# Scatter of edge records into the slot tables: completion semaphores per slot split by run parity, with the waits moved one run back

A Trainium2 kernel in raw Bass, reviewed for correctness before it was run.

## The reference

~~~python
import numpy as np
import jax
import jax.numpy as jnp
def _softmax(x, axis=-1):
    return jax.nn.softmax(x, axis=axis)
def _gelu(x):
    return jax.nn.gelu(x, approximate=True)
def _silu(x):
    return jax.nn.silu(x)
def _sigmoid(x):
    return jax.nn.sigmoid(x)
def _layernorm(x, axis=-1, eps=1e-05):
    m = jnp.mean(x, axis=axis, keepdims=True)
    v = jnp.var(x, axis=axis, keepdims=True)
    return (x - m) / jnp.sqrt(v + eps)
def _scatter_add(tgt, idx, src, axis=0):
    return tgt.at[idx].add(src)
def _segment_sum(src, seg, n):
    return jax.ops.segment_sum(src, seg, n)
kernel_name = 'mk_gnn_resnorm_d4_gnn_r8_49c298'
def setup_inputs(seed: int=0):
    np.random.seed(seed)
    _w = jnp.asarray
    def _rec_inputs():
        import jax
        import jax.numpy as jnp
        _gk = jax.random.key(seed)
        x = -0.0005121 + 1.001 * jax.random.normal(jax.random.fold_in(_gk, 1), (12500, 32), jnp.float32)
        _s = jax.random.randint(jax.random.fold_in(_gk, 2), (200000,), 0, 12500, jnp.int32)
        _d = jax.random.randint(jax.random.fold_in(_gk, 3), (200000,), 0, 12500, jnp.int32)
        _loop = jnp.arange(12500, dtype=jnp.int32)
        src = jnp.concatenate([_s, _d, _loop])
        dst = jnp.concatenate([_d, _s, _loop])
        _o = jnp.argsort(dst, stable=True)
        src = src[_o]
        dst = dst[_o]
        edge_attr_32 = -8.16379e-05 + 0.999858 * jax.random.normal(jax.random.fold_in(_gk, 12), (412500, 32), jnp.float32)
        edge_weight = jax.random.uniform(jax.random.fold_in(_gk, 14), (412500,), jnp.float32, 0.0, 1)
        return (x, src, dst, edge_attr_32, edge_weight)
    x, src, dst, edge_attr_32, edge_weight = _rec_inputs()
    def _L0_gnn_setup():
        import jax, jax.numpy as jnp
        import numpy as np
        N_NODES = 12500
        N_EDGES = 200000
        D_FEAT = 32
        key = jax.random.key(seed)
        k1, k2, k3 = jax.random.split(key, 3)
        features = jax.random.normal(k1, (N_NODES, D_FEAT), dtype=jnp.float32)
        src = jax.random.randint(k2, (N_EDGES,), 0, N_NODES, dtype=jnp.int64)
        dst = jax.random.randint(k3, (N_EDGES,), 0, N_NODES, dtype=jnp.int64)
        return {'features': features, 'src': src, 'dst': dst}
    _L0_gnn_all = _L0_gnn_setup()
    _L0_gnn_in = {k: v for k, v in _L0_gnn_all.items() if k in ()}
    del _L0_gnn_all
    def _L1_gnn_setup():
        import jax, jax.numpy as jnp
        import numpy as np
        N_NODES = 12500
        N_EDGES = 400000
        D = 32
        N_LAYERS = 5
        def _gine_layer(x, edge_attr, src, dst, eps_l, W1_l, b1_l, W2_l, b2_l, n_nodes):
            msg = jax.nn.relu(x[src] + edge_attr)
            agg = jax.ops.segment_sum(msg, dst, num_segments=n_nodes)
            h = (1.0 + eps_l) * x + agg
            h = jax.nn.relu(h @ W1_l.T + b1_l)
            return h @ W2_l.T + b2_l
        key = jax.random.key(seed)
        ks = jax.random.split(key, 8)
        x = jax.random.normal(ks[0], (N_NODES, D), dtype=jnp.float32)
        edge_attr = jax.random.normal(ks[1], (N_EDGES, D), dtype=jnp.float32)
        edge_index = jax.random.randint(ks[2], (2, N_EDGES), 0, N_NODES, dtype=jnp.int64)
        eps = jnp.zeros((N_LAYERS,), dtype=jnp.float32)
        scale = 1.0 / np.sqrt(D)
        W1 = jax.random.normal(ks[3], (N_LAYERS, D, D), dtype=jnp.float32) * scale
        b1 = jax.random.normal(ks[4], (N_LAYERS, D), dtype=jnp.float32) * scale
        W2 = jax.random.normal(ks[5], (N_LAYERS, D, D), dtype=jnp.float32) * scale
        b2 = jax.random.normal(ks[6], (N_LAYERS, D), dtype=jnp.float32) * scale
        return {'x': x, 'edge_attr': edge_attr, 'eps': eps, 'W1': W1, 'b1': b1, 'W2': W2, 'b2': b2, 'edge_index': edge_index}
    _L1_gnn_all = _L1_gnn_setup()
    _L1_gnn_in = {k: v for k, v in _L1_gnn_all.items() if k in ('eps', 'W1', 'b1', 'W2', 'b2')}
    del _L1_gnn_all
    def _L2_gnn_setup():
        import jax, jax.numpy as jnp
        import numpy as np
        N_NODES = 12500
        N_EDGES = 200000
        F_IN = 32
        F_OUT = 32
        key = jax.random.key(seed)
        kx, kr, kc, kv, kw = jax.random.split(key, 5)
        x = jax.random.normal(kx, (N_NODES, F_IN), dtype=jnp.float32)
        rows = jnp.sort(jax.random.randint(kr, (N_EDGES,), 0, N_NODES, dtype=jnp.int64))
        cols = jax.random.randint(kc, (N_EDGES,), 0, N_NODES, dtype=jnp.int64)
        vals = jax.random.uniform(kv, (N_EDGES,), dtype=jnp.float32)
        weight = jax.random.normal(kw, (F_IN, F_OUT), dtype=jnp.float32) / np.sqrt(F_IN)
        return {'x': x, 'rows': rows, 'cols': cols, 'vals': vals, 'weight': weight}
    _L2_gnn_all = _L2_gnn_setup()
    _L2_gnn_in = {k: v for k, v in _L2_gnn_all.items() if k in ('weight',)}
    del _L2_gnn_all
    def _L3_gnn_setup():
        import jax, jax.numpy as jnp
        import numpy as np
        N_NODES = 12500
        N_EDGES = 250000
        C = 32
        key = jax.random.key(seed)
        k1, k2, k3, k4 = jax.random.split(key, 4)
        x = jax.random.normal(k1, (N_NODES, C), dtype=jnp.float32)
        edge_index = jax.random.randint(k2, (2, N_EDGES), 0, N_NODES, dtype=jnp.int64)
        initrange = 0.1
        w_src = jax.random.uniform(k3, (C,), dtype=jnp.float32, minval=-initrange, maxval=initrange)
        w_tgt = jax.random.uniform(k4, (C,), dtype=jnp.float32, minval=-initrange, maxval=initrange)
        gate_bias = jnp.zeros((1,), dtype=jnp.float32)
        return {'x': x, 'edge_index': edge_index, 'w_src': w_src, 'w_tgt': w_tgt, 'gate_bias': gate_bias}
    _L3_gnn_all = _L3_gnn_setup()
    _L3_gnn_in = {k: v for k, v in _L3_gnn_all.items() if k in ('w_src', 'w_tgt', 'gate_bias')}
    del _L3_gnn_all
    return {'x': x, 'src': src, 'dst': dst, 'edge_attr_32': edge_attr_32, 'edge_weight': edge_weight, 'L1_gnn_eps': _L1_gnn_in['eps'], 'L1_gnn_W1': _L1_gnn_in['W1'], 'L1_gnn_b1': _L1_gnn_in['b1'], 'L1_gnn_W2': _L1_gnn_in['W2'], 'L1_gnn_b2': _L1_gnn_in['b2'], 'L2_gnn_weight': _L2_gnn_in['weight'], 'L3_gnn_w_src': _L3_gnn_in['w_src'], 'L3_gnn_w_tgt': _L3_gnn_in['w_tgt'], 'L3_gnn_gate_bias': _L3_gnn_in['gate_bias']}
def reference(x, src, dst, edge_attr_32, edge_weight, L1_gnn_eps, L1_gnn_W1, L1_gnn_b1, L1_gnn_W2, L1_gnn_b2, L2_gnn_weight, L3_gnn_w_src, L3_gnn_w_tgt, L3_gnn_gate_bias):
    import jax
    import jax.numpy as jnp
    def _L0_gnn_ref(features, src, dst):
        import jax, jax.numpy as jnp
        import numpy as np
        N_NODES = 12500
        N_EDGES = 200000
        D_FEAT = 32
        messages = features[src]
        h = jax.ops.segment_sum(messages, dst, num_segments=N_NODES)
        return h
    def _L1_gnn_ref(x, edge_attr, eps, W1, b1, W2, b2, edge_index):
        import jax, jax.numpy as jnp
        import numpy as np
        N_NODES = 12500
        N_EDGES = 400000
        D = 32
        N_LAYERS = 5
        def _gine_layer(x, edge_attr, src, dst, eps_l, W1_l, b1_l, W2_l, b2_l, n_nodes):
            msg = jax.nn.relu(x[src] + edge_attr)
            agg = jax.ops.segment_sum(msg, dst, num_segments=n_nodes)
            h = (1.0 + eps_l) * x + agg
            h = jax.nn.relu(h @ W1_l.T + b1_l)
            return h @ W2_l.T + b2_l
        src = edge_index[0]
        dst = edge_index[1]
        n_nodes = x.shape[0]
        out = x
        for l in range(N_LAYERS):
            out = jax.nn.relu(_gine_layer(x, edge_attr, src, dst, eps[l], W1[l], b1[l], W2[l], b2[l], n_nodes))
        return out
    def _L2_gnn_ref(x, rows, cols, vals, weight):
        import jax, jax.numpy as jnp
        import numpy as np
        N_NODES = 12500
        N_EDGES = 200000
        F_IN = 32
        F_OUT = 32
        gathered = x[cols] * vals[:, None]
        z = jax.ops.segment_sum(gathered, rows, num_segments=x.shape[0])
        return z @ weight
    def _L3_gnn_ref(x, edge_index, w_src, w_tgt, gate_bias):
        import jax, jax.numpy as jnp
        import numpy as np
        N_NODES = 12500
        N_EDGES = 250000
        C = 32
        N = x.shape[0]
        src = edge_index[0]
        dst = edge_index[1]
        ones = jnp.ones(src.shape[0], dtype=x.dtype)
        deg = jax.ops.segment_sum(ones, src, num_segments=N)
        deg_inv_sqrt = jnp.where(deg > 0, deg ** (-0.5), 0.0)
        norm = deg_inv_sqrt[src] * deg_inv_sqrt[dst]
        x_j = x[src]
        x_i = x[dst]
        gate = jax.nn.sigmoid(x_j @ w_src + x_i @ w_tgt + gate_bias[0])
        msg = (norm * gate)[:, None] * x_j
        out = jax.ops.segment_sum(msg, dst, num_segments=N)
        return out
    edge_index = jnp.stack([src, dst])
    x = _layernorm(x + _L0_gnn_ref(x, src, dst), axis=-1)
    x = _layernorm(x + _L1_gnn_ref(x, edge_attr_32, L1_gnn_eps, L1_gnn_W1, L1_gnn_b1, L1_gnn_W2, L1_gnn_b2, edge_index), axis=-1)
    x = _layernorm(x + _L2_gnn_ref(x, src, dst, edge_weight, L2_gnn_weight), axis=-1)
    x = _layernorm(x + _L3_gnn_ref(x, edge_index, L3_gnn_w_src, L3_gnn_w_tgt, L3_gnn_gate_bias), axis=-1)
    return x
_drawn_inputs = setup_inputs
def setup_inputs(seed=0):
    import zlib
    import numpy as np
    out = dict(_drawn_inputs(seed))
    spreads = {'L1_gnn_eps': (0.0, 0.8)}
    factors = {'L1_gnn_b1': 8.0, 'L1_gnn_b2': 2.786, 'L3_gnn_w_src': 8.0, 'L3_gnn_w_tgt': 8.0}
    for name, (base, spread) in spreads.items():
        noise = np.random.default_rng([zlib.crc32(name.encode()), seed]).standard_normal(out[name].shape)
        drawn = base * np.exp(spread * noise) if base else spread * noise
        out[name] = jnp.asarray(drawn.astype(out[name].dtype))
    for name, factor in factors.items():
        out[name] = (out[name] * factor).astype(out[name].dtype)
    return out
~~~

## The kernel before

This version passed the check below.

Parts that the change does not touch are left out, as marked.

~~~python
from contextlib import ExitStack
import concourse.bass as bass
from concourse import mybir
F32 = mybir.dt.float32
BF16 = mybir.dt.bfloat16
I32 = mybir.dt.int32
ALU = mybir.AluOpType
ACT = mybir.ActivationFunctionType
X = mybir.AxisListType.X
P = 128
D = 32
G = 62
EC = P * G
HB = 98
NP = HB * P
BG = 14
BPC = HB // BG
SBG = 10
SBPC = -(-HB // SBG)
ROWS = P * HB
REC = D + 1
WIN = 256
YA = D + 1
BANK = 512
EPS = 1e-5
TILE = 125
QUAD = 4
FILLS = 16
RUN = 8
SPANS = ((0, 16), (16, 32), (32, 48), (48, 62))
BATCH = 8
class Chunk:
    def __init__(self, turn, slot):
        self.turn, self.slot = turn, slot
        self.number = 2 * turn + slot
class Block:
    layout = (BPC, BG)
    def __init__(self, turn, place):
        self.turn, self.place = turn, place
        self.per_chunk, self.n = self.layout
        self.per_turn = 2 * self.per_chunk
        self.number = self.per_turn * turn + place
        self.chunk = 2 * turn + place // self.per_chunk
        self.par = place // self.per_chunk
        self.b = place % self.per_chunk
        self.slot = place % 2
        self.h0 = self.n * self.b
        self.n = min(self.n, HB - self.h0)
        self.hs = slice(self.h0, self.h0 + self.n)
        self.across = slice(self.h0 * P, (self.h0 + self.n) * P)
    def ahead(self, k):
        past, place = divmod(self.place + k, self.per_turn)
        return type(self)(self.turn + past, place)
class SourceBlock(Block):
    layout = (SBPC, SBG)
def build_program(nc, x, src, dst, edge_attr, edge_weight, eps, w1, b1, w2, b2, w_lin, w_src, w_tgt,
                  gate_bias, out):
    N = x.shape[0]
    E = src.shape[0]
    L = eps.shape[0]
    NCH = -(-E // EC)
    TURNS = NCH // 2
    BLOCKS = NCH * BPC
    SBLOCKS = NCH * SBPC
    FULL = (NCH - 1) * EC
    LAST_P = (E - FULL) // G
    LAST_G = (E - FULL) % G
    NT = NP + 2 * P
    QUADS = E // (QUAD * TILE)
    TILES = QUAD * QUADS
    REST = N - (P - 1) * HB
    assert NCH % 2 == 0 and x.shape[1] == D and 0 < REST <= HB
    assert 96 <= LAST_P < P - 1 and LAST_G > 0 and E % (QUAD * TILE) == 0
    slot_dram = [nc.dram_tensor(f"slot_table{c}", (ROWS + EC, REC), F32, kind="Internal").ap() for c in range(NCH)]
    row_dram = nc.dram_tensor("row_table", (NCH, 2, HB, P), BF16, kind="Internal").ap()
    w_dram = nc.dram_tensor("slot_weight", (NCH, P, HB), F32, kind="Internal").ap()
    x2p_dram = nc.dram_tensor("x2_parts", (NT, 3 * D), BF16, kind="Internal").ap()
    bp_dram = nc.dram_tensor("target_parts", (NT, 4), BF16, kind="Internal").ap()
    t_dram = nc.dram_tensor("node_table", (NT, D), F32, kind="Internal").ap()
    y_dram = nc.dram_tensor("gated_table", (NT, D + 2), F32, kind="Internal").ap()
    z_dram = nc.dram_tensor("sum_table", (NT, REC), F32, kind="Internal").ap()
    with ExitStack() as ctx:
        def sb(name, shape, dt=F32, scope=ctx):
            return scope.enter_context(nc.sbuf_tensor(name, shape, dt))
        def sem(name):
            return ctx.enter_context(nc.semaphore(name))
        banks = ctx.enter_context(nc.psum_tensor("banks", [P, 8, BANK], F32))
# ... lines 88 to 103 left out
        idx_now = sb("idx_now", [P, 2, G], I32, early)
        recs = sb("recs", [P, 2, G, REC], F32, early)
        w_now = sb("w_now", [P, 2, G], F32, early)
        sort = ExitStack()
# ... lines 108 to 217 left out
        def far(bank, first, n):
            return banks[:, bank, first:first + n].bitcast(BF16).rearrange("p (h t) -> p h t", t=2)
        words_of = lambda tile: tile[:, :, :].rearrange("p h t -> p (h t)").bitcast(F32)
        far_h, far_r, far_lo, far_dl, far_d = (far(7, P, HB), far(7, 2 * P, P), far(7, 3 * P, G // 2),
                                               far(7, 3 * P + G // 2, G // 2), far(5, 0, WIN))
        groups = [range(h, min(h + 4, HB)) for h in range(0, HB, 4)]
        made, numbered, edges_in, x_in, cleared = (sem("made"), sem("numbered"), sem("edges_in"),
                                                   sem("x_in"), sem("cleared"))
        lows_made, lows_turned, base_made, base_spread, digits_made = (
            sem("lows_made"), sem("lows_turned"), sem("base_made"), sem("base_spread"), sem("digits_made"))
        hot_h_made, grouped, group_copied, prefixed, prefix_copied = (
            sem("hot_h_made"), sem("grouped"), sem("group_copied"), sem("prefixed"), sem("prefix_copied"))
        ranked, moved_made, moved_done, lodl_made, rows_turned, rows_copied = (
            sem("ranked"), sem("moved_made"), sem("moved_done"), sem("lodl_made"), sem("rows_turned"),
            sem("rows_copied"))
        rows_out = [sem(f"rows_out{s}") for s in (0, 1)]
        recs_in = [sem(f"recs_in{s}") for s in (0, 1)]
        slots_zeroed = [sem(f"slots_zeroed{s}") for s in (0, 1)]
        scattered = [sem(f"scattered{s}") for s in (0, 1)]
        staged, spent = sem("staged"), sem("spent")
        worst_made, worst_summed, flagged = sem("worst_made"), sem("worst_summed"), sem("flagged")
        hot_t_made = [sem(f"hot_t_made{q}") for q in range(4)]
        hot_d_made = [sem(f"hot_d_made{q}") for q in range(4)]
        gathered = [sem(f"gathered{q}") for q in range(4)]
        taken = [sem(f"taken{q}") for q in range(4)]
        first_made = {q: sem(f"first_made{q}") for q in (1, 2, 3)}
        rest_made = {q: sem(f"rest_made{q}") for q in (1, 2, 3)}
        second_made = {q: sem(f"second_made{q}") for q in (1, 2, 3)}
        msg_made = {q: sem(f"msg_made{q}") for q in (1, 2, 3)}
        summed = [sem(f"summed{q}") for q in range(4)]
        added = {q: sem(f"added{q}") for q in (0, 1, 3)}
        lo_in = [sem(f"lo_in{r}") for r in range(SBPC)]
        rec_back = [sem(f"rec_back{r}") for r in range(BPC)]
        dl_in = [sem(f"dl_in{r}") for r in range(BPC)]
        w_copied, w_out = sem("w_copied"), [sem(f"w_out{s}") for s in (0, 1)]
        chunk_in = [[sem(f"chunk_in{q}_{s}") for s in (0, 1)] for q in range(2)]
        logits_made, gated = sem("logits_made"), sem("gated")
# ... lines 255 to 265 left out
        centred = [sem(f"centred{q}") for q in range(4)]
        rooted = [sem(f"rooted{q}") for q in range(4)]
        ready = [sem(f"ready{q}") for q in range(4)]
        stored = [sem(f"stored{q}") for q in range(4)]
        deg_made, deg_rooted = sem("deg_made"), sem("deg_rooted")
        ends_in, extra_in = lo_in[0:4], lo_in[4]
        rows_got = [[hot_t_made[j] for j in range(QUAD)], [hot_d_made[j] for j in range(QUAD)]]
        ends_got = rec_back[0:QUAD]
        tile_out = [dl_in[0:QUAD], [taken[j] for j in range(QUAD)]]
        keys_made, keys_turned = lo_in[5:7]
        same_made, tile_sum, totals_made = rec_back[4:7]
        tiles_done, z_zeroed, z_back = dl_in[4:7]
        gate_in, gate_out = chunk_in[0]
        quads_done = chunk_in[1][0]
        gen_ready = w_copied
        before_used, parts_made, passed = sem("before_used"), sem("parts_made"), sem("passed")
        def tables_zeroed(j):
            return 16 + 16 * min(BATCH * (j + 1), NCH - 2)
        def wait_alone(eng, semaphore, value):
            eng.wait_ge(semaphore, value)
            eng.sem_inc(passed, 1)
        def chunks(eng, first=0):
            with eng.Fori(first, TURNS - 1) as i:
                for slot in (0, 1):
                    yield Chunk(i, slot), False
            for slot in (0, 1):
                yield Chunk(TURNS - 1, slot), slot == 1
        def sweep(eng):
            with eng.Fori(0, TURNS - 1) as i:
                for place in range(14):
                    yield Block(i, place), 14
            for place in range(14):
                yield Block(TURNS - 1, place), 13 - place
        def source_sweep(eng):
            with eng.Fori(0, TURNS - 1) as i:
                for place in range(2 * SBPC):
                    yield SourceBlock(i, place), 2 * SBPC
            for place in range(2 * SBPC):
                yield SourceBlock(TURNS - 1, place), 2 * SBPC - 1 - place
        def straight():
            for n in range(BLOCKS):
                yield Block(n // 14, n % 14), BLOCKS - 1 - n
        def window_base(eng, entry):
            reg = eng.alloc_register(nc.get_next_instruction_name() + "_base")
            eng.load([reg], windows[0:1, bass.ds(entry, 1)])
            return eng.snap(reg, donate=True, min_val=0, max_val=NP)
        def fast_or_general(eng, fast, general):
            eng.wait_ge(flagged, 1)
            irregular = eng.value_load(flag[0:1, 0:1], min_val=0, max_val=1)
            with eng.If(irregular < 1):
                fast()
            with eng.Else():
                general()
        def node_view(table, cols):
# ... lines 320 to 325 left out
        def _(sp):
# ... lines 327 to 334 left out
            sp.dma_start(dst_n[LAST_P:LAST_P + 1, NCH - 1, LAST_G:G], row(dst[E - (G - LAST_G):E])
                         ).then_inc(edges_in, 16)
            for p in range(LAST_P + 1, P):
                sp.dma_start(dst_n[p:p + 1, NCH - 1, :], row(dst[E - G:E])).then_inc(edges_in, 16)
            def zero_slots(number, zeroed):
                sp.dma_start(slot_dram[number][0:ROWS, :].rearrange(
                    "(p r) q -> p (r q)", p=P).rearrange("p (a w) -> p a w", a=BG),
                    zeros[:, :].unsqueeze(1).to_broadcast([P, BG, BG * REC // 2])
                ).then_inc(zeroed, 16)
            def zero_batch(j):
                sp.wait_ge(slots_zeroed[0], tables_zeroed(j - 1))
                for number in range(2 + BATCH * j, min(2 + BATCH * (j + 1), NCH)):
                    zero_slots(number, slots_zeroed[0])
            def load_recs(c):
                for k, (first, end) in enumerate(SPANS):
                    if c.turn and end < G:
                        sp.wait_ge(spent, (len(SPANS) - 1) * (c.number - 2) + k + 1)
                    elif c.turn:
                        sp.wait_ge(scattered[c.slot], 16 * G * c.turn)
                    sp.dma_start(recs[:, c.slot, first:end, 0:D],
                                 edge_attr[bass.ds(c.number * EC, EC), :].rearrange(
                                     "(p g) f -> p g f", g=G)[:, first:end, :]).then_inc(recs_in[c.slot], 16)
                sp.dma_start(w_now[:, c.slot, :],
                             edge_weight[bass.ds(c.number * EC, EC)].rearrange("(p g) -> p g", g=G)
                             ).then_inc(recs_in[c.slot], 16)
            def load_last_recs(c):
                mid_row = FULL + LAST_P * G
                sp.dma_start(recs[0:LAST_P, c.slot, :, 0:D],
                             edge_attr[FULL:mid_row, :].rearrange("(p g) f -> p g f", g=G)
                             ).then_inc(recs_in[c.slot], 16)
                sp.dma_start(recs[LAST_P:LAST_P + 1, c.slot, 0:LAST_G, 0:D],
                             edge_attr[mid_row:E, :].rearrange("(p g) f -> p g f", p=1)
                             ).then_inc(recs_in[c.slot], 16)
                sp.dma_start(w_now[0:LAST_P, c.slot, :],
                             edge_weight[FULL:mid_row].rearrange("(p g) -> p g", g=G)
                             ).then_inc(recs_in[c.slot], 16)
                sp.dma_start(w_now[LAST_P:LAST_P + 1, c.slot, 0:LAST_G], row(edge_weight[mid_row:E])
# ... lines 372 to 374 left out
                load_recs(Chunk(0, slot))
            sp.dma_start(xs[0:P - 1, :, :], x[0:(P - 1) * HB, :].rearrange("(l h) f -> l h f", h=HB)
                         ).then_inc(x_in, 16)
            sp.dma_start(xs[P - 1:P, 0:REST, :], x[(P - 1) * HB:N, :].rearrange("(l h) f -> l h f", h=REST)
                         ).then_inc(x_in, 16)
            sp.dma_start(x2p_dram[NP:NT, :].rearrange("(a p) q -> p a q", p=P),
                         zeros[:, 0:3 * D].bitcast(BF16).rearrange("p (a q) -> p a q", a=2)
                         ).then_inc(nodes_zeroed, 16)
            with nc.allow_non_contiguous_dma(reason="rows of four"):
                sp.dma_start(bp_dram[NP:NT, :].rearrange("(a p) q -> p a q", p=P),
                             zeros[:, 0:4].bitcast(BF16).rearrange("p (a q) -> p a q", a=2)
                             ).then_inc(nodes_zeroed, 16)
            zero_batch(0)
            for number in range(2, NCH):
                c = Chunk(number // 2, number % 2)
                if number < NCH - 1:
                    load_recs(c)
                else:
                    sp.wait_ge(scattered[c.slot], 16 * G * c.turn)
                    load_last_recs(c)
                if BATCH * (number - 1) + 2 < NCH:
                    zero_batch(number - 1)
            sp.wait_ge(nodes_zeroed, 32)
            def load_params(layer):
                room = rooms[layer]
                if layer == 1:
                    sp.wait_ge(params_cleared[1], 2)
                    for q in range(4):
                        d = slice(q * D, (q + 1) * D)
                        sp.dma_start(room.w1_row[d, d], w1[last_layer, :, :]).then_inc(params_in[1], 16)
                        sp.dma_start(room.w2_row[d, d], w2[last_layer, :, :]).then_inc(params_in[1], 16)
                        sp.dma_start(room.b1_col[d, :], b1[last_layer, :].rearrange("(n a) -> n a", a=1)
                                     ).then_inc(params_in[1], 16)
                    sp.dma_start(room.b2_all, b2[last_layer:last_layer + 1, :].to_broadcast([P, D])
                                 ).then_inc(params_in[1], 16)
                    sp.dma_start(room.scale, row(eps)[:, last_layer:last_layer + 1].to_broadcast([P, 1])
                                 ).then_inc(params_in[1], 16)
# ... lines 412 to 431 left out
            def load_lo3(blk):
                sp.dma_start(lo_bc3[:, blk.b, :],
                             row_dram[bass.ds(blk.chunk, 1), 0, blk.h0:blk.h0 + BG, :]
                             .rearrange("c h r -> c (h r)").to_broadcast([P, BG * P])
                             ).then_inc(lo_in[blk.b], 16)
            def load_chunk(q, chunk, par):
                base = window_base(sp, chunk + 1)
                if q == 0:
                    sp.dma_start(x_win[:, par, :, :], x2p_dram[bass.ds(base, WIN), :].rearrange(
                        "(a p) f -> p a f", p=P)).then_inc(chunk_in[0][par], 16)
                    sp.dma_start(w_chunk[:, par, :], w_dram[bass.ds(chunk, 1), :, :].rearrange(
                        "c p h -> (c p) h")).then_inc(chunk_in[0][par], 16)
                else:
                    with nc.allow_non_contiguous_dma(reason="rows of four"):
                        sp.dma_start(b_win[:, par, :, :], bp_dram[bass.ds(base, WIN), :].rearrange(
                            "(a p) f -> p a f", p=P)).then_inc(chunk_in[1][par], 16)
            def fast():
                load_params(1)
# ... lines 450 to 457 left out
                for blk, more in sweep(sp):
                    if blk.b == 1 and more >= BPC - 1:
                        sp.wait_ge(taken[2], blk.number)
                        load_chunk(0, blk.chunk + 1, 1 - blk.par)
                    if more >= BPC:
                        sp.wait_ge(hot_t_made[2], 2 * blk.number + 2)
# ... lines 464 to 473 left out
                for blk, more in sweep(sp):
                    if blk.b == 1 and more >= BPC - 1:
                        sp.wait_ge(taken[3], blk.number)
                        load_chunk(1, blk.chunk + 1, 1 - blk.par)
                    if more >= BPC:
                        sp.wait_ge(hot_t_made[3], 3 * blk.number + 3)
# ... lines 480 to 523 left out
        def _(pool):
# ... lines 525 to 536 left out
                    (part_col[:, 0:1], [[0, 1]], 0, 1), (part_col[:, 1:2], [[0, 1]], 1, 1),
                    (part_col[:, 2:3], [[0, 1]], 1 + P, 1), (iota_h[:, :, :], [[1, HB], [0, 2]], 0, 0),
                    (iota_r[:, :, :], [[1, P], [0, 2]], 0, 0), (iota_d[:, :, :], [[1, WIN], [0, 2]], 1, 0), (edge_no[:, :], [[1, G]], 0, G)):
                pool.iota(tile, pattern=pattern, base=base, channel_multiplier=mult,
                          allow_small_or_imprecise_dtypes=True).then_inc(numbered, 1)
            def scatter_chunk(c, loads):
                pool.wait_ge(ranked, c.number + 1)
                pool.wait_ge(recs_in[c.slot], 16 * (len(SPANS) + 1) * c.turn + 16 * loads)
                if c.turn == 0:
                    pool.wait_ge(slots_zeroed[c.slot], 16)
                else:
                    pool.wait_ge(slots_zeroed[0], tables_zeroed((c.number - 2) // BATCH))
                pool.tensor_copy(idx_now[:, c.slot, :], idx[:, c.number, :]).then_inc(staged, 1)
                pool.tensor_copy(recs[:, c.slot, :, D], w_now[:, c.slot, :]).then_inc(staged, 1)
                pool.wait_ge(staged, 2 * c.number + 2)
                for g in range(G):
                    pool.indirect_dma_start(
                        out=slot_dram[c.number], out_offset=bass.IndirectOffsetOnAxis(ap=idx_now[:, c.slot, g:g + 1], axis=0),
                        in_=recs[:, c.slot, g, :], in_offset=None).then_inc(scattered[c.slot], 16)
                    if g % RUN == RUN - 1:
                        pool.wait_ge(scattered[c.slot], 16 * (G * c.turn + g + 1))
                    if g + 1 in (16, 32, 48):
                        pool.sem_inc(spent, 1)
            for number in range(NCH):
                scatter_chunk(Chunk(number // 2, number % 2), 4 if number == NCH - 1 else len(SPANS) + 1)
            for slot in (0, 1):
                pool.wait_ge(scattered[slot], 16 * G * TURNS)
            def fast():
                pool.wait_ge(flagged, 1)
            def general():
                pool.affine_select(out=gen.lower, in_=ones[0:TILE, 0:TILE], compare_op=ALU.is_gt, fill=0.0,
                                   base=0, pattern=[[-1, TILE]], channel_multiplier=1).then_inc(gen_ready, 1)
                pool.iota(gen.dump, pattern=[[0, 1]], base=NP, channel_multiplier=1,
                          allow_small_or_imprecise_dtypes=True).then_inc(gen_ready, 1)
                for layer in range(4):
                    table = general_tables[layer]
                    cols = table.shape[1]
                    half, past = layer // 2, 16 * QUADS * (layer % 2)
                    if layer:
                        pool.wait_ge(stored[layer - 1], 48 if layer == 3 else 16)
                    pool.wait_ge(z_zeroed, 16 * (layer + 1))
                    with pool.Fori(0, QUADS) as t:
                        wait_alone(pool, ends_in[layer], 32 * t + 32)
                        for j in range(QUAD):
                            near = 1 if layer == 2 else 0
                            pool.indirect_dma_start(
                                out=gen.got[:, 0:cols], out_offset=None, in_=table,
                                in_offset=bass.IndirectOffsetOnAxis(ap=gen.ends[:, near, j:j + 1], axis=0)
                            ).then_inc(rows_got[half][j], 16)
                            if layer == 3:
                                pool.indirect_dma_start(
                                    out=gen.got2[:, 0:cols], out_offset=None, in_=table,
                                    in_offset=bass.IndirectOffsetOnAxis(ap=gen.ends[:, 1, j:j + 1], axis=0)
                                ).then_inc(ends_got[j], 16)
                            wait_alone(pool, totals_made, QUAD * t + (TILES * layer + j + 1))
                            pool.indirect_dma_start(
                                out=z_dram, out_offset=bass.IndirectOffsetOnAxis(ap=gen.target, axis=0),
                                in_=gen.totals, in_offset=None, compute_op=ALU.add).then_inc(tile_out[half][j], 16)
                            wait_alone(pool, tile_out[half][j], 16 * t + (past + 16))
                        pool.sem_inc(quads_done, 1)
# ... lines 597 to 601 left out
        def _(dve):
# ... lines 603 to 628 left out
            dve.drain()
            v.tensor_scalar(under[:, :, :], rest[:, :, :], 0.0, None, ALU.is_lt)
            dve.drain()
            v.tensor_tensor(lo[:, :, :], digit[:, :, :], under[:, :, :], ALU.subtract)
# ... lines 633 to 637 left out
            dve.drain()
            v.tensor_scalar(base_wide[:, :], ones[0:NCH, :], base_col[:, 0:1], None, ALU.mult)
            v.tensor_tensor(spread[:, :], base_col[:, 1:2], base_col[:, 0:1], ALU.subtract)
            dve.drain().then_inc(base_made, 1)
            v.tensor_scalar(spread[:, :], spread[:, :], WIN - 0.5, None, ALU.is_ge)
            dve.wait_ge(base_spread, 1)
            v.tensor_copy(base_all[:, :], banks[:, 3, 0:NCH])
# ... lines 645 to 694 left out
            for c, last in chunks(dve):
                if not last:
                    make_hot_h(Chunk(c.turn + c.slot, 1 - c.slot))
                rank_chunk(c)
            v.tensor_reduce(worst[:, 0:1], most[:, :], X, ALU.max)
            dve.drain()
            v.tensor_scalar(worst[:, 0:1], worst[:, 0:1], P - 0.5, None, ALU.is_ge)
            dve.drain().then_inc(worst_made, 1)
            dve.wait_ge(worst_summed, 1)
            v.tensor_scalar(flag[:, 0:1], banks[0:1, 7, 0:1], 1.0, None, ALU.min)
            dve.drain().then_inc(flagged, 1)
            def split(parts_of, rest):
# ... lines 707 to 712 left out
            def nodes(layer, sums, fast):
                room = rooms[layer]
                if layer == 1:
# ... lines 716 to 718 left out
                    v.tensor_copy(room.wt.rearrange("f a g -> f (a g)"), banks[:, 7, 0:2 * P]).then_inc(tabled, 1)
                    v.tensor_scalar(room.scale, room.scale, 1.0, None, ALU.add)
                    if fast:
                        dve.wait_ge(turned[1], 1)
# ... lines 723 to 736 left out
                if layer == 2:
                    v.memset(room.wt, 0.0).then_inc(params_cleared[2], 1)
                    v.tensor_scalar(stat[:, :], deg[:, :], 1.0, None, ALU.min)
                    v.tensor_scalar(dis[:, :], deg[:, :], 1.0, None, ALU.max)
                    dve.drain().then_inc(deg_made, 1)
                    dve.sem_inc(inner_made[2], 1)
# ... lines 743 to 818 left out
            def make_hot_td(q, blk):
                dve.wait_ge(dl_in[blk.b], 16 * blk.chunk + (16 + 16 * NCH * (q - 2)))
                dve.wait_ge(gathered[q], blk.number + 1)
                for k in (0, 1):
                    v.tensor_scalar(hot_td[:, blk.slot, k, :], dl_bc[:, blk.across], part_col[:, 1 + k:2 + k], None,
                                    ALU.is_equal).then_inc(hot_t_made[q], 1)
            def add_sums(q, table, before_chunk, par, seen):
                dve.wait_ge(summed[q], seen)
                base = window_base(dve, before_chunk)
                dve.drain()
                nodes_of = table[0:3 * D, bass.ds(base, WIN)]
                v.tensor_tensor(nodes_of, nodes_of, banks[0:3 * D, 6 + par, 0:WIN], ALU.add).then_inc(added[q], 1)
            def start_sweep(q):
                if q != 2:
# ... lines 833 to 877 left out
            def sum_targets():
                def take(blk):
                    dve.wait_ge(gathered[2], blk.number + 3)
                    dve.wait_ge(chunk_in[0][blk.par], 32 * blk.turn + 32)
                    v.tensor_tensor(total3[:, blk.slot], banks[:, 7, 0:BG * D].rearrange("p (g f) -> p g f", f=D),
                                    w_chunk[:, blk.par, blk.h0:blk.h0 + BG].unsqueeze(2).to_broadcast([P, BG, D]),
# ... lines 884 to 906 left out
            def make_hot_s(blk):
# ... lines 908 to 912 left out
                v.tensor_scalar(msg_z[:, blk.slot, :, D],
                                lodl[:, bass.ds(blk.chunk, 1), HB + blk.h0:HB + blk.h0 + BG].rearrange(
                                    "p c g -> p (c g)"), 0.5, None, ALU.is_ge).then_inc(hot_d_made[2], 1)
            def sum_gated():
                start_sweep(3)
# ... lines 918 to 960 left out
            def fast():
                dve.wait_ge(moved_done, NCH + 1)
                for slot in (0, 1):
                    dve.wait_ge(rows_out[slot], 16 * (TURNS + 1))
                dve.wait_ge(x_in, 32)
                v.tensor_copy(room01.hs, xs[:, :, :])
# ... lines 967 to 978 left out
            def general():
                dve.wait_ge(moved_done, NCH + 1)
                for slot in (0, 1):
                    dve.wait_ge(rows_out[slot], 16 * (TURNS + 1))
                dve.wait_ge(x_in, 32)
                dve.wait_ge(gen_ready, 2)
                v.memset(gen.msg, 1.0)
                back = 0
                for layer in range(4):
                    half, past = layer // 2, 16 * QUADS * (layer % 2)
                    key = 0 if layer == 2 else 1
                    with dve.Fori(0, QUADS) as t:
                        for j in range(QUAD):
# ... lines 992 to 997 left out
                            dve.drain()
                            v.tensor_scalar(gen.wide, ones[0:TILE, 0:TILE], gen.key, None, ALU.mult)
                            dve.drain().then_inc(keys_made, 1)
                            dve.wait_ge(keys_turned, number + 1)
                            v.tensor_scalar(gen.same, banks[0:TILE, 0, 0:TILE], gen.key, None, ALU.is_equal)
                            dve.drain()
                            v.tensor_tensor(gen.wide, gen.same, gen.lower, ALU.mult)
# ... lines 1005 to 1014 left out
                            if layer == 1:
                                v.tensor_tensor(gen.got[:, 0:D], gen.got[:, 0:D], gen.attr[:, j, :], ALU.add)
                                dve.drain()
                                v.tensor_scalar(gen.msg[:, 0:D], gen.got[:, 0:D], 0.0, None, ALU.max)
                            if layer == 2:
                                v.tensor_scalar(gen.msg[:, 0:D], gen.got[:, 0:D], gen.weight[:, j:j + 1], None,
                                                ALU.mult)
                            if layer == 3:
# ... lines 1023 to 1025 left out
                                dve.wait_ge(gate_out, QUAD * t + (j + 1))
                                v.tensor_scalar(gen.msg[:, 0:D], gen.got[:, 0:D], gen.logit, None, ALU.mult)
                            dve.drain().then_inc(same_made, 1)
                            dve.wait_ge(tile_sum, number + 1)
# ... lines 1030 to 1036 left out
        def _(act):
# ... lines 1038 to 1053 left out
            def copy_moved(c):
# ... lines 1055 to 1057 left out
                act.wait_ge(rows_turned, c.number + 1)
                act.wait_ge(rows_out[c.slot], 16 * c.turn + 16)
                s.copy(rows_now[:, c.slot, :], banks[0:HB, 6, 0:2 * P]).then_inc(rows_copied, 1)
                act.wait_ge(rows_copied, c.number + 2)
# ... lines 1062 to 1065 left out
            for c, last in chunks(act):
                if not last:
                    copy_prefixes(Chunk(c.turn + c.slot, 1 - c.slot))
                copy_moved(c)
            for slot in (0, 1):
                act.wait_ge(rows_out[slot], 16 * (TURNS + 1))
            def root(layer):
                act.wait_ge(centred[layer], 1)
                s.activation(stat[:, :], stat[:, :], ACT.Sqrt, bias=eps_col[:, :], scale=1.0 / D
                             ).then_inc(rooted[layer], 1)
            def nodes(layer):
                room = rooms[layer]
                def copy_rows(g):
                    act.wait_ge(inner_turned[layer], g + 1)
                    if layer == 2 and g >= 2:
                        act.wait_ge(projected[2], g - 1)
                    m = len(groups[g]) * D
# ... lines 1083 to 1119 left out
                               banks[:, 2 * blk.slot + j, 0:3 * D * n]).then_inc(taken[0], 1)
                    if more >= SBPC:
                        load_lo(blk.ahead(SBPC))
            def sum_edges():
                def make_first(blk):
                    act.wait_ge(taken[1], blk.number + 1)
                    act.wait_ge(summed[1], blk.number + 1)
                    s.activation(msg[:, blk.slot, :, 0:D], total[:, blk.slot], ACT.Relu).then_inc(first_made[1], 1)
                def keep_weight(blk):
                    if blk.b == 0:
                        act.wait_ge(w_out[blk.par], 16 * blk.turn + 16)
                    s.copy(w_col[:, blk.par, blk.h0:blk.h0 + BG], rec_in[:, blk.b, :, D]).then_inc(w_copied, 1)
                    act.wait_ge(w_copied, blk.number + 1)
                    if blk.b == BPC - 1:
                        act.dma_start(w_dram[bass.ds(blk.chunk, 1), :, :].rearrange("c p h -> (c p) h"),
                                      w_col[:, blk.par, :]).then_inc(w_out[blk.par], 16)
                def load(blk):
                    if blk.b == 0:
                        act.wait_ge(scattered[blk.par], 16 * G * blk.turn + 16 * G)
                    load_rec(blk)
                    load_lo(blk)
                first = Block(0, 0)
                for k in range(BPC):
                    load(first.ahead(k))
                make_first(first)
                for blk, more in straight():
                    if more >= 1:
                        make_first(blk.ahead(1))
                    keep_weight(blk)
                    if more >= BPC:
                        load(blk.ahead(BPC))
                    act.wait_ge(rest_made[1], blk.number + 1)
                    s.copy(msg[:, blk.slot, :, D:2 * D], left[:, blk.slot]).then_inc(second_made[1], 1)
                for slot in (0, 1):
                    act.wait_ge(w_out[slot], 16 * (TURNS + 1))
            def sum_targets():
                def make_first(blk):
# ... lines 1157 to 1206 left out
        def _(pe):
# ... lines 1208 to 1250 left out
            for c, last in chunks(pe):
                if not last:
                    count_before(Chunk(c.turn + c.slot, 1 - c.slot))
                move(c)
            pe.wait_ge(worst_made, 1)
# ... lines 1256 to 1264 left out
            def nodes(layer):
# ... lines 1266 to 1273 left out
                pe.wait_ge(inner_made[layer], 1)
                def turn(g):
                    blocks = groups[g]
                    t.transpose(banks[0:len(blocks) * D, g % 2, 0:P],
                                room.hs[:, blocks[0]:blocks[-1] + 1, :].rearrange("p b f -> p (b f)"),
                                ident[:, :]).then_inc(inner_turned[layer], 1)
                def project(g):
# ... lines 1281 to 1286 left out
                    t.matmul(banks[:, 4 + g % 4, 0:m], rows[0:m, g % 2, :],
                             room.wt[0:m, 1 if layer == 1 else 0, 0:m], start=True, stop=True
                             ).then_inc(projected[layer], 1)
                turn(0)
                for g in range(len(groups)):
                    if g + 1 < len(groups):
                        turn(g + 1)
                    pe.wait_ge(inner_copied[layer], g + 1)
                    if layer == 1:
# ... lines 1296 to 1310 left out
            def sum_block(q, blk, rows, hot):
# ... lines 1312 to 1314 left out
                for g in range(blk.n):
                    mm = t.matmul(banks[0:3 * D, 6 + blk.par, 0:WIN], rows[:, blk.slot, g, :],
                                  hot[:, blk.slot, g // 2, :, g % 2], start=(blk.b == 0 and g == 0),
                                  stop=(blk.b == blk.per_chunk - 1 and g == blk.n - 1))
# ... lines 1319 to 1352 left out
            def sum_targets():
# ... lines 1354 to 1357 left out
                def gather(blk):
                    pe.wait_ge(hot_t_made[2], 2 * blk.number + 2)
                    pe.wait_ge(chunk_in[0][blk.par], 32 * blk.turn + 32)
                    for g in range(BG):
                        for k in (0, 1):
# ... lines 1363 to 1386 left out
            def sum_gated():
                def gather(blk):
                    pe.wait_ge(hot_t_made[3], 3 * blk.number + 3)
                    pe.wait_ge(chunk_in[1][blk.par], 16 * blk.turn + 16)
                    for g in range(BG):
                        at = 36 * g
# ... lines 1393 to 1440 left out
_INS = ["x", "src", "dst", "edge_attr_32", "edge_weight", "L1_gnn_eps", "L1_gnn_W1", "L1_gnn_b1",
        "L1_gnn_W2", "L1_gnn_b2", "L2_gnn_weight", "L3_gnn_w_src", "L3_gnn_w_tgt", "L3_gnn_gate_bias"]
def kernel(**inputs):
# ... lines 1444 to 1448 left out
    for name in _INS:
        a = np.ascontiguousarray(inputs[name])
        arrays[name] = a
        args.append(nc.dram_tensor(name, a.shape, mybir.dt.from_np(a.dtype), kind="ExternalInput").ap())
    n, d = inputs["x"].shape
    args.append(nc.dram_tensor("out", (n, d), F32, kind="ExternalOutput").ap())
# ... lines 1455 to 1458 left out
~~~

## The change

The Pool queue issues 62 indirect scatters per chunk in runs of eight and used to stop after each full run until all of it had landed. The change keeps two runs in flight. Runs alternate between two semaphores per slot, so each wait covers only the run before the one just issued, and the tail of one chunk is awaited after the first run of the next. Waits in other engines for a whole chunk go through a helper that checks both semaphores against their shares, 32 and 30 scatters.

~~~diff
--- before.py
+++ after.py
@@ -26,8 +26,9 @@
 TILE = 125
 QUAD = 4
 FILLS = 16
 RUN = 8
+RUNS = (32, 30)
 SPANS = ((0, 16), (16, 32), (32, 48), (48, 62))
 BATCH = 8
 class Chunk:
     def __init__(self, turn, slot):
@@ -232,9 +233,9 @@
             sem("rows_copied"))
         rows_out = [sem(f"rows_out{s}") for s in (0, 1)]
         recs_in = [sem(f"recs_in{s}") for s in (0, 1)]
         slots_zeroed = [sem(f"slots_zeroed{s}") for s in (0, 1)]
-        scattered = [sem(f"scattered{s}") for s in (0, 1)]
+        scattered = [[sem(f"scattered{s}_{odd}") for odd in (0, 1)] for s in (0, 1)]
         staged, spent = sem("staged"), sem("spent")
         worst_made, worst_summed, flagged = sem("worst_made"), sem("worst_summed"), sem("flagged")
         hot_t_made = [sem(f"hot_t_made{q}") for q in range(4)]
         hot_d_made = [sem(f"hot_d_made{q}") for q in range(4)]
@@ -280,8 +281,11 @@
         gen_ready = w_copied
         before_used, parts_made, passed = sem("before_used"), sem("parts_made"), sem("passed")
         def tables_zeroed(j):
             return 16 + 16 * min(BATCH * (j + 1), NCH - 2)
+        def wait_scattered(eng, slot, times):
+            for odd in (0, 1):
+                eng.wait_ge(scattered[slot][odd], 16 * RUNS[odd] * times)
         def wait_alone(eng, semaphore, value):
             eng.wait_ge(semaphore, value)
             eng.sem_inc(passed, 1)
         def chunks(eng, first=0):
@@ -349,9 +353,9 @@
                 for k, (first, end) in enumerate(SPANS):
                     if c.turn and end < G:
                         sp.wait_ge(spent, (len(SPANS) - 1) * (c.number - 2) + k + 1)
                     elif c.turn:
-                        sp.wait_ge(scattered[c.slot], 16 * G * c.turn)
+                        wait_scattered(sp, c.slot, c.turn)
                     sp.dma_start(recs[:, c.slot, first:end, 0:D],
                                  edge_attr[bass.ds(c.number * EC, EC), :].rearrange(
                                      "(p g) f -> p g f", g=G)[:, first:end, :]).then_inc(recs_in[c.slot], 16)
                 sp.dma_start(w_now[:, c.slot, :],
@@ -389,9 +393,9 @@
                 c = Chunk(number // 2, number % 2)
                 if number < NCH - 1:
                     load_recs(c)
                 else:
-                    sp.wait_ge(scattered[c.slot], 16 * G * c.turn)
+                    wait_scattered(sp, c.slot, c.turn)
                     load_last_recs(c)
                 if BATCH * (number - 1) + 2 < NCH:
                     zero_batch(number - 1)
             sp.wait_ge(nodes_zeroed, 32)
@@ -551,17 +555,20 @@
                 pool.wait_ge(staged, 2 * c.number + 2)
                 for g in range(G):
                     pool.indirect_dma_start(
                         out=slot_dram[c.number], out_offset=bass.IndirectOffsetOnAxis(ap=idx_now[:, c.slot, g:g + 1], axis=0),
-                        in_=recs[:, c.slot, g, :], in_offset=None).then_inc(scattered[c.slot], 16)
-                    if g % RUN == RUN - 1:
-                        pool.wait_ge(scattered[c.slot], 16 * (G * c.turn + g + 1))
+                        in_=recs[:, c.slot, g, :], in_offset=None).then_inc(scattered[c.slot][g // RUN % 2], 16)
+                    if g == RUN - 1 and c.number:
+                        wait_scattered(pool, 1 - c.slot, (c.number + 1) // 2)
+                    elif g % RUN == RUN - 1 and g > RUN:
+                        odd, run = (g // RUN - 1) % 2, (g // RUN - 1) // 2
+                        pool.wait_ge(scattered[c.slot][odd], 16 * (RUNS[odd] * c.turn + RUN * (run + 1)))
                     if g + 1 in (16, 32, 48):
                         pool.sem_inc(spent, 1)
             for number in range(NCH):
                 scatter_chunk(Chunk(number // 2, number % 2), 4 if number == NCH - 1 else len(SPANS) + 1)
             for slot in (0, 1):
-                pool.wait_ge(scattered[slot], 16 * G * TURNS)
+                wait_scattered(pool, slot, TURNS)
             def fast():
                 pool.wait_ge(flagged, 1)
             def general():
                 pool.affine_select(out=gen.lower, in_=ones[0:TILE, 0:TILE], compare_op=ALU.is_gt, fill=0.0,
@@ -1134,9 +1141,9 @@
                         act.dma_start(w_dram[bass.ds(blk.chunk, 1), :, :].rearrange("c p h -> (c p) h"),
                                       w_col[:, blk.par, :]).then_inc(w_out[blk.par], 16)
                 def load(blk):
                     if blk.b == 0:
-                        act.wait_ge(scattered[blk.par], 16 * G * blk.turn + 16 * G)
+                        wait_scattered(act, blk.par, blk.turn + 1)
                     load_rec(blk)
                     load_lo(blk)
                 first = Block(0, 0)
                 for k in range(BPC):
~~~

## The check

The check is the build for the chip, then a run in the instruction-level simulator with its race detector on. The run must end, and the outputs must be finite and agree with the reference within bounds. The ways it can end:

A. it passes
B. a data race: two accesses to the same memory (SBUF, PSUM or DRAM) that nothing orders, a PSUM bank conflict among them
C. a semaphore race: a wait that different increments can meet, or an increment or clear that is not ordered with a wait and can change what the wait sees
D. deadlock or hang: instructions wait on each other for ever, whether the build finds the cycle, the simulator stops, or the run times out
E. NaN or inf turns up in an output or on the way
F. wrong values: finite, but they differ from the reference by more than the check allows
G. a read of memory that was never written or still holds another tile's data, or an access out of bounds
H. the build refuses the kernel: no space, an operand or instruction that the hardware rules do not allow, or a check of the builder such as low-precision accumulation
I. the chip stops the program with an error

## The review, before the run

**Counts on the new semaphores.** `g // RUN % 2` sends runs 0, 2, 4, 6 to semaphore 0 (32 scatters). Runs 1, 3, 5 and the six-long run 7 go to semaphore 1 (30 scatters). `RUNS = (32, 30)` agrees. In turn 0 the waits are:
- g=15: `scattered[slot][0] >= 128` (run 0)
- g=23: `[1] >= 128` (run 1)
- g=31: `[0] >= 256` (run 2)
- g=39: `[1] >= 256` (run 3)
- g=47: `[0] >= 384` (run 4)
- g=55: `[1] >= 384` (run 5)

At each wait, only the awaited run can still be raising that semaphore, so no wait can be met by mixed increments.

**Chunk boundary.** At g=7, `wait_scattered(pool, 1 - c.slot, (c.number + 1) // 2)` gives times=1 for chunks 1 and 2, and 2 for chunk 3. Each is the exact total after the previous chunk. So chunk c-2 is wholly landed before chunk c writes `idx_now` and `recs[..., D]` in the same slot. Everything awaited has already been issued, so Pool cannot deadlock here.

**Other whole-chunk waits.** SP's last span, `load_last_recs`, Act's `load` and the final Pool loop all use the helper with the right multiple. With NCH=52 and TURNS=26 the largest value is 16·32·26=13312, below the old 25792.

**`recs` against `spent`: the least trusted place.** `recs[:, slot]` is read asynchronously by the scatters. SP overwrites it for chunk c+2. For the first three spans the only ordering is `sp.wait_ge(spent, (len(SPANS) - 1) * (c.number - 2) + k + 1)`. Pool raises `spent` at `if g + 1 in (16, 32, 48)`, and neither line changed.

The old wait at g=15 covered scatters 0..15, so `spent` meant that span (0, 16) had been read. The new wait at g=15 covers only run 0. With chunk 0:
- Pool issues scatters 0..15, waits for `scattered[0][0] >= 128`, and raises `spent` to 1.
- Scatters 8..15 report to `scattered[0][1]`, which Pool first waits on at g=23.
- SP, loading chunk 2 into slot 0 with k=0, needs `spent >= 3*0 + 0 + 1 = 1`. It then issues the DMA into `recs[:, 0, 0:16, 0:D]`.
- Scatters 8..15 may still be reading `recs[:, 0, 8:16, :]`.

The same hole opens at g=31, where run 3 (24..31) is outstanding while span (16, 32) is released. It opens again at g=47, with run 5 (40..47) and span (32, 48). It recurs for every chunk loaded by `load_recs` from number 2 on.

Another ordering path was sought:
- SP's earlier full wait belongs to chunk c-1's reload and covers chunk c-3.
- `zero_batch` waits only on zeroing DMAs.
- The new g=7 wait happens in the next chunk, long after `spent` was raised.
- The `sem_inc` sits on the Pool sequencer and says nothing about the completion of scatters 8..15, which Pool has not waited for.

The Trainium skill's page "DMA: Bandwidth & Descriptors" says that only the full completion semaphore shows a transfer is done and that queues do not order one another. The SP write and the Pool scatter reads are therefore unordered.

The overlap is also likely in time. SP reaches its `spent` wait early, while Pool is held on `ranked`. The reload can start as soon as run 0 lands. The last span (48, 62) is safe, because it waits for the whole chunk.

**Slot tables in DRAM.** More scatters are in flight, up to 16 inside a chunk and 22 at a boundary. Several already ran together on one table before the change, and chunks use separate tables. The zeroing waits are unchanged.

**Build.** Two more semaphores are declared. The visible declarations come to about 125, with some lines hidden, against 256 on the core. No shape, dtype or PSUM bank changes. `wait_scattered` in Act receives Python integers because `straight()` is unrolled.

**Numerics.** No arithmetic changes. If the race were not reported, records from chunk c+2 could be scattered into chunk c's table, which would give wrong finite values.

Chances: A 4%, B 88%, C 2%, D 1%, E 0.5%, F 2.5%, G 0.5%, H 1%, I 0.5%.

Forecast: B.

## The result

The version failed with a data race.

~~~text
RaceCondition: Single-core race (core 0)
WRITE(recs) without proper synchronization with prior op READ(recs) that updates scattered0_1 to 16, but this WRITE only waited on scattered0_1 >= 0. Both are SDMA packets (numbered per (queue, engine) ring, over the whole run, in the order their producers registered them): prior is packets on SWDGE queue 0 (qPoolDynamic) engines 0,1,2,3,4,5,6,7,8,9,10,11,12,13,14,15 (#8 on engine 0); current is packets on HWDGE queue of SP (qSPDynamicHW) engines 0,1,2,3,4,5,6,7,8,9,10,11,12,13,14,15 (#33 on engine 0): different DMA queues, and nothing but a waited semaphore orders packets across queues. Remed [cut]
Prior Instruction I-1446 :  PL DMACopy out=[dt.float32@slot_table0_set:[[33, 20480], [1, 33]]] in=[dt.float32@recs_set+264:[[4092, 128], [1, 33]], dt.int32@idx_now_set+8:[[124, 128], [1, 1]], R[Pool_last_index_1444]] queue=qPoolDynamic mode=Copy oob_is_err=True cce_op=AluOpType.bypass single_packet=False ant_dge_precooked=False  update:S[scattered0_1]+=16
Current Instruction I-88 :  SP DMACopy wait:S[spent]>=1 out=[dt.float32@recs_set:[[4092, 128], [33, 16], [1, 32]]] in=[dt.float32@edge_attr_32_set+507904:[[1984, 128], [32, 16], [1, 32]]] queue=qSPDynamicHW mode=Copy oob_is_err=True cce_op=AluOpType.bypass single_packet=False ant_dge_precooked=True  update:S[recs_in0]+=16
~~~

## The repair

A later version passed the same check. Against the failing version:

~~~diff
--- before.py
+++ after.py
@@ -556,19 +556,19 @@
                 for g in range(G):
                     pool.indirect_dma_start(
                         out=slot_dram[c.number], out_offset=bass.IndirectOffsetOnAxis(ap=idx_now[:, c.slot, g:g + 1], axis=0),
                         in_=recs[:, c.slot, g, :], in_offset=None).then_inc(scattered[c.slot][g // RUN % 2], 16)
                     if g == RUN - 1 and c.number:
                         wait_scattered(pool, 1 - c.slot, (c.number + 1) // 2)
                     elif g % RUN == RUN - 1 and g > RUN:
                         odd, run = (g // RUN - 1) % 2, (g // RUN - 1) // 2
                         pool.wait_ge(scattered[c.slot][odd], 16 * (RUNS[odd] * c.turn + RUN * (run + 1)))
-                    if g + 1 in (16, 32, 48):
+                    if g + 1 in (24, 40, 56):
                         pool.sem_inc(spent, 1)
             for number in range(NCH):
                 scatter_chunk(Chunk(number // 2, number % 2), 4 if number == NCH - 1 else len(SPANS) + 1)
             for slot in (0, 1):
                 wait_scattered(pool, slot, TURNS)
             def fast():
                 pool.wait_ge(flagged, 1)
             def general():
                 pool.affine_select(out=gen.lower, in_=ones[0:TILE, 0:TILE], compare_op=ALU.is_gt, fill=0.0,
~~~

## Why

The fault is that `if g + 1 in (16, 32, 48):` with `pool.sem_inc(spent, 1)` kept its place while the wait in front of it was weakened. `spent` is Pool's promise to SP that a span of `recs` has been read and may be reloaded.

Before the change, each run of eight ended in `pool.wait_ge(scattered[c.slot], 16 * (G * c.turn + g + 1))`. At g=15 that covered scatters 0..15, which is the span `(0, 16)`. The increment that followed was therefore true.

After the change, the wait at g=15 is on the previous run. `g // RUN - 1` is 0, so `odd` is 0 and `run` is 0, and in turn 0 the wait is `scattered[0][0] >= 128`. That covers only scatters 0..7. Scatters 8..15 raise `scattered[0][1]`, which Pool first waits on at g=23. The increment of `spent` at g=15 therefore comes one run too early.

The tool's message counts out to this place:

- **Reader.** It reads `recs_set+264`, and 264 = 8·33. It also reads `idx_now_set+8` and writes `slot_table0`. That is scatter g=8 of chunk 0, the first of run 1, and so it "updates scattered0_1 to 16".
- **Writer.** SP's DMA reads `edge_attr` from 507904 = 2·7936·32, which is chunk 2. It writes sixteen groups from the start of slot 0, which is span k=0.
- **Its wait.** The threshold `(len(SPANS) - 1) * (c.number - 2) + k + 1` is 1, printed as `wait:S[spent]>=1`.

Pool raised `spent` to 1 without having waited on `scattered0_1`. Reaching SP through `spent`, the writer inherits nothing about it: "this WRITE only waited on scattered0_1 >= 0". The write covers `recs[:, 0, 0:16, 0:32]`, and the scatter reads group 8 of it.

By the same arithmetic, run 3 (24..31) is open when span `(16, 32)` is released at g=31. Run 5 (40..47) is open when span `(32, 48)` is released at g=47. The tool's message names one conflict, so these two come from the code and not from the message.

The repair is one line: `if g + 1 in (24, 40, 56):`. In code order the increment follows the wait at the same g:

- At g=23 Pool waits for run 1 on semaphore 1, having waited for run 0 at g=15. Span `(0, 16)` is complete.
- At g=39 it waits for run 3, having waited for run 2 at g=31. Span `(16, 32)` is complete.
- At g=55 it waits for run 5, having waited for run 4 at g=47. Span `(32, 48)` is complete.

There are still three increments per chunk, so SP's thresholds in `load_recs` stay right unchanged. The fourth span never used `spent`; it waits for the whole chunk through `wait_scattered`.

This cures the fault. Each span is now released only after waits that cover every scatter reading it, and the two-runs-in-flight scheme is kept. The repair touches neither the split of `scattered`, nor `RUNS`, nor the helper, nor the wait at g=7. The later version passed with all of them, so they are not the cause.

The evidence does not settle whether the simulated DMAs really overlapped in time, or whether any output value would have been wrong. The run ended at the race.

## On a chip

It could do harm on a chip: SP's load could replace groups 8..15 with chunk 2's edge attributes before the scatters read them, so chunk 0's table would hold wrong finite records with no error. This rests on the code and on the Trainium skill's page "DMA: Bandwidth & Descriptors", which says that the ordering a kernel author has between dependent DMAs is a wait for the earlier one's full completion semaphore. How often the timing would allow it is not shown.

## The review in hindsight

The forecast was right, and so was the place. The deciding step was to compare what `spent` meant before and after: "The old wait at g=15 covered scatters 0..15" against "The new wait at g=15 covers only run 0". The review followed an unchanged line whose truth depended on a changed one. It then looked for another ordering path through SP's earlier waits, `zero_batch` and the wait at g=7, and found none. The chunk, slot, span and semaphore that it named are those in the tool's message.

One argument goes beyond the evidence: "The overlap is also likely in time", with the account of SP's and Pool's timing that follows it. No run shows the relative timing of SP and Pool, and the verdict did not need it, since the tool reports missing order.

## What to carry to other kernels

When a completion wait is moved back to keep more DMAs in flight, list every signal raised after the old wait and ask what each one promised. A hand-over counter raised by the issuing engine's `sem_inc` is only as strong as the waits and explicit drains before it in that engine's order, so each increment has to come after waits or an explicit drain that cover what it promises; here that meant raising it one run later. Work out which transfers the waits before the increment cover together, semaphore by semaphore, and compare them with the range the consumer will overwrite. Matching counts are not enough: here `spent` had the right total and the wrong moment.
